# A change to a kernel

A Trainium2 kernel in raw Bass. Each change is traced through the code before it is run; then its result is given, and at the end why.

## The kernel

This version passes the check below. Parts that the changes do not touch are left out, as marked.

~~~python
from contextlib import ExitStack
import concourse.bass as bass
from concourse import mybir
FP32 = mybir.dt.float32
FP32R = mybir.dt.float32r
ALU = mybir.AluOpType
ACT = mybir.ActivationFunctionType
P = 128
B, N, D = 16, 512, 384
H = 8
DH = D // H
F = 1536
TT = N // P
KT = D // P
JT = F // P
LAST = B - 1
EPS_RMS = 1e-6
EPS_LN = 1e-5
BIG = 3.0e38
DMA = 16
def pieces_of_head(h):
    out, f, end = [], h * DH, (h + 1) * DH
    while f < end:
        t = f // P
        n = min(end, (t + 1) * P) - f
        out.append((t, f - t * P, f - h * DH, n))
        f += n
    return out
def heads_of_tile(t):
# ... lines 30 to 35 stand in the diff
SIDE = {0: ["k2"], 1: ["v0", "v1"], 2: ["v2", "v3"], 6: ["q0"], 8: ["k0"], 10: ["q1"], 12: ["k1"], 14: ["q2"]}
# ... lines 37 to 40 left out
SHARED_USES = [s for p in range(PAIRS) for s in ([f"pv{(p // 2 - 1) % H}"] if p % 2 else []) + SIDE.get(p, [])]
# ... lines 42 to 52 left out
def use_before(step, b):
    at = SHARED_USES.index(step)
# ... lines 55 to 65 left out
def pairs_of(b, p):
    if isinstance(b, int) and not 0 <= b + p // PAIRS < B:
        return []
    return [pair_at(b, p)]
def wait_past(eng, sem, value):
    if isinstance(value, int) and value <= 0:
        return
    eng.wait_ge(sem, value)
def wait_apart(eng, sem, value, passed):
    if isinstance(value, int):
        wait_past(eng, sem, value)
    else:
        eng.compute_val(value)
        eng.wait_ge(passed, 1)
        eng.wait_ge(sem, value)
class Shared:
    def __init__(self, nc, stack):
        def sb(name, shape, dt=FP32):
# ... lines 84 to 103 stand in the diff
            return ctx.enter_context(nc.sbuf_tensor(name, shape, dt))
        def pb(name, shape):
            return ctx.enter_context(nc.psum_tensor(name, shape, FP32))
        def sem(name):
            return ctx.enter_context(nc.semaphore(name))
# ... lines 109 to 116 left out
        v_s = sb("v_s", [P, TT, H, V_COLS], FP32R)
        adj_s = sb("adj_s", [P, TT, N])
        adj_first = sb("adj_first", [P, 2, N])
        probs = sb("probs", [P, 8, N])
        pT_hi = sb("pT_hi", [P, 2, TT, TT, P], FP32R)
        pT_lo = sb("pT_lo", [P, 2, TT, TT, P], FP32R)
# ... lines 123 to 134 stand in the diff
        w_loaded = {n: sem(f"w{n}_loaded") for n in "qkv"}
        consts_loaded = sem("consts_loaded")
        xT_loaded = sem("xT_loaded")
        adj_loaded = [sem(f"adj_loaded{i}") for i in range(2)]
        adj_first_loaded = sem("adj_first_loaded")
        zeroed = sem("zeroed")
        consts_ready = sem("consts_ready")
        w_step = sem("w_step")
        w_ready = {n: sem(f"w{n}_split") for n in "qkv"}
        xT_hi_done = sem("xT_hi_done")
# ... lines 145 to 147 left out
        proj_lo = sem("proj_lo")
        stacked = {n: [sem(f"{n}_stacked{t}") for t in range(KT)] for n in "qk"}
        v_ready = sem("v_ready")
        v_hi_done = sem("v_hi_done")
# ... lines 152 to 161 stand in the diff
        pv_ready = sem("pv_ready")
        ctx_staged = sem("ctx_staged")
        ctx_stored = [sem(f"ctx_stored{i}") for i in range(2)]
        bq_scaled = sem("bq_scaled")
# ... lines 166 to 172 stand in the diff
            return (TT * h + qt) % 8
        def pair_no(b, h, pair):
            return 2 * H * b + 2 * h + pair + 1
        def proj_at(kind, t):
            return PROJECTIONS.index(f"{kind}{t}")
        def proj_no(b, kind, t):
            return 2 * KT * b + proj_at(kind, t) + 1
# ... lines 180 to 185 left out
        def _(sp):
            def load_xT(b):
                sp.dma_start(xT_raw[:, :, :], xT[b].rearrange("(k p) n -> p k n", p=P)).then_inc(xT_loaded, DMA)
            def load_adj(tile, b, pair, loaded):
                rows = adj[b, 2 * pair * P:2 * (pair + 1) * P, :]
                sp.dma_start(tile, rows.rearrange("(t p) k -> p t k", p=P)).then_inc(loaded, DMA)
            def load_adj_pair(b, pair):
                wait_apart(sp, logits_ready, score_no(b - 1, H - 1, 2 * pair + 1), zeroed)
                load_adj(adj_s[:, 2 * pair:2 * pair + 2, :], b, pair, adj_loaded[pair])
            def stack_projection(b, kind, t, earlier):
                if not isinstance(earlier, int) or earlier >= 0:
                    wait_apart(sp, scores_ready, score_no(earlier, heads_of_tile(t)[-1], TT - 1), zeroed)
                wait_apart(sp, proj_lo, proj_no(b, kind, t), zeroed)
                sp.wait_ge(proj_hi, proj_hi_no(b, kind, t, len(PARTS_HI[kind])))
                for h in heads_of_tile(t):
                    for tile, src, dst, n in pieces_of_head(h):
                        if tile != t:
                            continue
                        for part, row in enumerate((dst, DH + dst)):
                            if kind == "q":
                                to = q_both[row:row + n, h, :, :]
                                part_of = stage[kind][src:src + n, part:part + 2, :]
                            else:
                                to, part_of = k_hl[row:row + n, h, :], stage[kind][src:src + n, part, :]
# ... lines 210 to 218 stand in the diff
                        sp.wait_ge(xT_split, KT * (b + 1))
                        load_xT(b + 1)
                    if p == 1 and not last:
                        wait_apart(sp, logits_ready, score_no(b, 0, 1), zeroed)
                        load_adj(adj_first[:, :, :], b + 1, 0, adj_first_loaded)
# ... lines 224 to 230 stand in the diff
                    for step, kind, t in steps_of(p - 1, b, "qk"):
                        of = batch_of(step, b)
                        stack_projection(of, kind, t, of - 1)
                    for of, h, _ in context_at(b, p):
                        store_context(of, h)
            wide = probs[:, :, :].rearrange("p a n -> p (a n)")
            for i, (n, w) in enumerate((("q", wq), ("k", wk), ("v", wv))):
                sp.dma_start(wide[:, i * KT * D:(i + 1) * KT * D].rearrange("p (k n) -> p k n", k=KT),
                             w.rearrange("(k p) n -> p k n", p=P)).then_inc(w_loaded[n], DMA)
                if n == "q":
                    load_xT(0)
# ... lines 242 to 248 stand in the diff
            sp.dma_start(wo_raw, wo.rearrange("(k p) d -> p k d", p=P)).then_inc(wo_loaded, DMA)
# ... lines 250 to 252 left out
            with sp.Fori(1, LAST) as b:
                batch(b)
# ... lines 255 to 282 stand in the diff
                               base=0, pattern=[[-1, P]], channel_multiplier=1).then_inc(consts_ready, 1)
# ... lines 284 to 286 left out
            pool.tensor_copy(shared.wo_hi[:, :, :], wo_raw).then_inc(wo_hi_done, 1)
# ... lines 288 to 295 stand in the diff
            batch(LAST, last=True)
        @block.scalar
        def _(act):
            def project_hi(b, kind, t, bank):
                act.wait_ge(proj_ready, proj_no(b, kind, t))
# ... lines 301 to 304 left out
                bias = bq_c if kind == "q" else bk_c
                nc.scalar.activation(stage[kind][:, 0, :], ps_g[bank][:, :], ACT.Identity,
                                     bias=bias[:, t:t + 1]).then_inc(proj_hi, 1)
# ... lines 308 to 311 left out
            def xT_high(b, k):
                act.wait_ge(xT_loaded, DMA * (b + 1))
                wait_past(act, v_ready, TT * b)
                nc.scalar.activation(xT_hi[:, k, :], xT_raw[:, k, :], ACT.Copy).then_inc(xT_hi_done, 1)
            def v_hi(b, kt):
                act.wait_ge(v_ready, TT * b + kt + 1)
                wait_past(act, pv_ready, H * b)
                nc.scalar.activation(v_s[:, kt, :, 0:DH],
                                     ps_g[shared_bank(f"v{kt}")][:, 0:D].rearrange("p (h d) -> p h d", h=H),
                                     ACT.Copy)\
# ... lines 322 to 331 stand in the diff
                nc.scalar.activation(pT_hi[:, h % 2, 2 * pair:2 * pair + 2, :, :],
                                     ps_t[pair][:, :, :].rearrange("p q (k i) -> p q k i", k=TT), ACT.Copy)\
# ... lines 334 to 343 stand in the diff
                    for of, h, pair in pairs_of(b, p + AHEAD):
                        exponent(of, h, 2 * pair)
                        exponent(of, h, 2 * pair + 1)
                    for of, h, _ in context_at(b, p):
                        stage_context(of, h)
                    for step, kind, t in steps_of(p, b, ("v", "q", "k")):
                        if kind == "v":
                            v_hi(b, t)
                        else:
                            project_hi(batch_of(step, b), kind, t, shared_bank(step))
                    if p in XT_AT and not last:
# ... lines 355 to 361 stand in the diff
                project_hi(0, step[0], int(step[1]), shared_bank(step, prologue=True))
            for step in PROLOGUE_USES[:-1]:
                prologue_hi(step)
            for p in range(AHEAD):
# ... lines 366 to 374 left out
        def _(dve):
            def project_lo(b, kind, t, bank):
                dve.wait_ge(proj_hi, proj_hi_no(b, kind, t, 1))
                bias = bq_c if kind == "q" else bk_c
                nc.vector.scalar_tensor_tensor(out=stage[kind][:, 1, :], in0=ps_g[bank][:, :],
                                               scalar=bias[:, t:t + 1], in1=stage[kind][:, 0, :].bitcast(FP32),
                                               op0=ALU.add, op1=ALU.subtract).then_inc(proj_lo, 1)
            def v_lo(b, kt):
                dve.wait_ge(v_hi_done, TT * b + kt + 1)
                nc.vector.tensor_tensor(v_s[:, kt, :, LO:V_COLS],
                                        ps_g[shared_bank(f"v{kt}")][:, 0:D].rearrange("p (h d) -> p h d", h=H),
                                        v_s[:, kt, :, 0:DH].bitcast(FP32), ALU.subtract).then_inc(v_lo_done, 1)
            def logits(b, h, pair):
                for qt in (2 * pair, 2 * pair + 1):
                    at = ring(h, qt)
                    rows = adj_first[:, qt, :] if h == 0 and pair == 0 else adj_s[:, qt, :]
                    wait_apart(dve, scores_ready, score_no(b, h, qt), consts_loaded)
                    if h == 0 and pair == 0:
                        wait_apart(dve, adj_first_loaded, DMA * (b + 1), consts_loaded)
                    elif h == 0 or h == 1 and pair == 0:
# ... lines 395 to 417 stand in the diff
                nc.vector.tensor_tensor(pT_lo[:, h % 2, s, :, :].rearrange("p q k i -> p (q k i)"),
# ... lines 419 to 437 stand in the diff
            steps = 0
            for i, n in enumerate("qkv"):
                w_raw = wide[:, i * KT * D:(i + 1) * KT * D]
                dve.wait_ge(w_loaded[n], DMA)
                if n == "q":
                    nc.vector.tensor_scalar(w_raw, w_raw, DH ** -0.5, None, ALU.mult).then_inc(w_step, 1)
# ... lines 444 to 447 left out
                steps += 1
# ... lines 449 to 455 stand in the diff
            dve.wait_ge(w_ready["v"], 1)
            def prologue_lo(step):
                project_lo(0, step[0], int(step[1]), shared_bank(step, prologue=True))
            for step in PROLOGUE_USES[:-1]:
# ... lines 460 to 474 stand in the diff
                user, of = use_before(step, b)
# ... lines 476 to 478 left out
                elif kind == "pv":
                    pe.wait_ge(ctx_staged, H * of + no + 1)
                else:
                    pe.wait_ge(proj_lo, proj_no(of, kind, no))
# ... lines 483 to 500 left out
            def scores(b, h, qt):
# ... lines 502 to 505 left out
                wait_past(pe, logits_ready, score_no(b, h, qt) - 2)
                toks = slice(qt * P, (qt + 1) * P)
                nc.tensor.matmul(ps_s[qt % 2][:, :], lhsT=q_both[:, h, 0, toks], rhs=k_hl[:, h, :],
                                 start=True, stop=False)
# ... lines 510 to 517 stand in the diff
                        last = nc.tensor.transpose(ps_t[pair][:, j, kt * P:(kt + 1) * P],
                                                   probs[:, ring(h, 2 * pair + j), kt * P:(kt + 1) * P],
                                                   ident[:, :])
                last.then_inc(transposed, 1)
            def attend(b, h):
                if h == 0:
                    pe.wait_ge(v_lo_done, TT * b + TT)
                pe.wait_ge(pT_lo_done, pair_no(b, h, 1))
# ... lines 526 to 532 left out
            def batch(b):
                for p in range(PAIRS):
                    for of, h, pair in pairs_of(b, p + AHEAD):
                        scores(of, h, 2 * pair)
                        scores(of, h, 2 * pair + 1)
                    transpose_probs(b, p // 2, p % 2)
                    for of, h, _ in context_at(b, p):
                        wait_for_bank(f"pv{h}", b)
                        attend(of, h)
                    for step, kind, t in steps_of(p, b, ("v", "q", "k")):
                        wait_for_bank(step, b)
                        if kind == "v":
                            project_v(t)
                        else:
                            of = batch_of(step, b)
                            if t == 0 and kind == "q":
                                pe.wait_ge(xT_split, KT * (of + 1))
                            project(kind, t, shared_bank(step))
            pe.wait_ge(consts_ready, 3)
            pe.wait_ge(xT_split, KT)
            def prologue_project(i):
                step = PROLOGUE_USES[i]
                pe.wait_ge(w_ready[step[0]], 1)
                if i >= 2:
                    pe.wait_ge(proj_lo, i - 1)
# ... lines 558 to 566 left out
            with pe.Fori(1, LAST) as b:
                batch(b)
# ... lines 569 to 575 stand in the diff
            return ctx.enter_context(nc.sbuf_tensor(name, shape, dt))
        def pb(name, shape):
            return ctx.enter_context(nc.psum_tensor(name, shape, FP32))
# ... lines 579 to 585 stand in the diff
        w2_lo = sb("w2_lo", [P, JT, D], FP32R)
        ctx_hi = sb("ctx_hi", [P, KT, N], FP32R)
        ctx_lo = sb("ctx_lo", [P, KT, N], FP32R)
        x1 = sb("x1", [P, TT, D])
        x1T_hi = sb("x1T_hi", [P, KT, N], FP32R)
        x1T_lo = sb("x1T_lo", [P, KT, N], FP32R)
        hidden = sb("hidden", [P, BUFS, N])
        h_hi = sb("h_hi", [P, JT, N], FP32R)
        h_lo = sb("h_lo", [P, JT, N], FP32R)
        y = sb("y", [P, TT, D])
# ... lines 596 to 601 stand in the diff
        gamma1_b = sb("gamma1_b", [P, D])
        alpha2_b = sb("alpha2_b", [P, D])
        gamma2_b = sb("gamma2_b", [P, D])
# ... lines 605 to 614 left out
        ps_x = [pb(f"ps_x{i}", [P, N]) for i in range(KT)]
        ps_y = [pb(f"ps_y{i}", [P, N]) for i in range(2)]
        chunk_loaded = [sem(f"chunk_loaded{i}") for i in range(6)]
        chunk_hi = sem("chunk_hi")
# ... lines 619 to 625 stand in the diff
        xbo_ready = sem("xbo_ready")
# ... lines 627 to 660 left out
        CHUNKS = []
        for k, buf in enumerate((y, z, hidden)):
            CHUNKS.append((flat(buf[:, :, :]), w1[k * P:(k + 1) * P, :], w1_hi[:, k, :], w1_lo[:, k, :]))
        for j, buf in zip(range(0, JT, JC), (y, z, z)):
# ... lines 665 to 673 left out
        def _(sp):
            def rows(ap):
                return ap.rearrange("(t p) d -> p t d", p=P)
            def load_chunk(i):
                if i in CHUNK_BEFORE:
                    sp.wait_ge(chunk_lo, CHUNK_BEFORE[i] + 1)
                buf, src, _, _ = CHUNKS[i]
                if len(src.shape) == 3:
                    buf = buf.rearrange("p (a b) -> p a b", b=src.shape[2])
# ... lines 683 to 690 left out
            def batch(b, first=False, two_more=True, last=False):
                if first:
                    sp.wait_ge(ctx_split, KT)
                    shared.load_context(sp, ctx_dram, 1)
                elif two_more:
                    wait_apart(sp, ctx_split, KT * (b + 2), consts_loaded)
                    shared.load_context(sp, ctx_dram, b + 2)
                if not first:
                    for t in (TT - 2, TT - 1):
                        store(b - 1, t)
                    wait_apart(sp, out_stored, DMA * TT * b, consts_loaded)
                    load_z_rows(b)
                if not last:
                    wait_apart(sp, xb2_ready, TT * (b + 1), consts_loaded)
                    wait_apart(sp, x1_transposed, KT * (b + 1), consts_loaded)
                    load_x1_rows(b + 1)
                if first:
                    load_chunk(5)
                    sp.wait_ge(chunk_lo, 6)
                    load_z_rows(b)
                    sp.wait_ge(ctx_split, KT * 2)
# ... lines 712 to 717 stand in the diff
                sp.dma_start(tile[:, :], vector.partition_broadcast(P)).then_inc(first_consts_loaded, DMA)
            load_chunk(1)
            load_chunk(2)
            sp.dma_start(b1_c[:, :], b1T).then_inc(consts_loaded, DMA)
            for tile, vector in ((b2_b, b2), (alpha2_b, alpha2), (gamma2_b, gamma2)):
                sp.dma_start(tile[:, :], vector.partition_broadcast(P)).then_inc(consts_loaded, DMA)
# ... lines 724 to 732 left out
            sp.wait_ge(out_stored, DMA * TT * B)
        @block.gpsimd
        def _(pool):
# ... lines 736 to 749 left out
            def add_bo(b):
                pool.wait_ge(x1_rows_loaded, DMA * (b + 1))
                for t in range(TT):
                    pool.tensor_tensor(x1[:, t, :], x1[:, t, :], bo_b[:, :], ALU.add).then_inc(xbo_ready, 1)
            def first_norm(b):
                def add_gamma(t):
                    pool.wait_ge(scaled1, TT * b + t + 1)
                    pool.tensor_tensor(x1[:, t, :], x1[:, t, :], gamma1_b[:, :], ALU.add).then_inc(x1_ready, 1)
# ... lines 758 to 762 left out
            def batch(b, first=False, two_more=True, last=False):
# ... lines 764 to 770 stand in the diff
                for t in range(TT):
                    pool.tensor_tensor(y[:, t, :], x1[:, t, :], b2_b[:, :], ALU.add).then_inc(xb2_ready, 1)
                if not last:
                    add_bo(b + 1)
                pool.wait_ge(z_rows_loaded, DMA * (b + 1))
                for t in range(TT):
                    pool.tensor_tensor(z[:, t, :], z[:, t, :], gamma2_b[:, :], ALU.add).then_inc(xg_ready, 1)
# ... lines 778 to 784 stand in the diff
                        inverse_std(b, t - 1)
            pool.memset(minus_half[:, :], -0.5).then_inc(consts_ready, 1)
            pool.memset(ident[:, :], 0.0).then_inc(consts_ready, 1)
            pool.wait_ge(consts_ready, 2)
            pool.affine_select(out=ident[:, :], in_=ident[:, :], compare_op=ALU.not_equal, fill=1.0,
                               base=0, pattern=[[-1, P]], channel_multiplier=1).then_inc(consts_ready, 1)
# ... lines 791 to 793 left out
            pool.wait_ge(consts_loaded, 4 * DMA)
# ... lines 795 to 799 left out
            inverse_std(LAST, TT - 1)
        @block.scalar
        def _(act):
            def split_chunk(i):
# ... lines 804 to 812 stand in the diff
                nc.scalar.activation(squares[n][:, :], rows[:, t, :], ACT.Square,
                                     accum_out=sum_sq[n][:, t:t + 1]).then_inc(squared, 1)
            def x1T_high(b, k):
                act.wait_ge(x1_transposed, KT * b + k + 1)
                wait_past(act, up_ready, JT * b)
                nc.scalar.activation(x1T_hi[:, k, :], ps_x[k][:, :], ACT.Copy).then_inc(x1T_hi_done, 1)
            def batch(b, first=False, two_more=True, last=False):
                for j in range(JT):
                    act.wait_ge(up_ready, JT * b + j + 1)
                    wait_past(act, h_lo_done, JT * b + j + 1 - BUFS)
                    nc.scalar.activation(hidden[:, j % BUFS, :], ps_h[j % BUFS][:, :], ACT.Silu,
                                         bias=b1_c[:, j:j + 1]).then_inc(hidden_ready, 1)
                    if j == 0:
                        wait_past(act, down_ready, TT * b)
                    act.wait_ge(hidden_ready, JT * b + j + 1)
                    nc.scalar.activation(h_hi[:, j, :], hidden[:, j % BUFS, :], ACT.Copy).then_inc(h_hi_done, 1)
                    if first and j in CHUNK_AT:
                        split_chunk(CHUNK_AT[j])
                    if first and j in CTX_AT:
                        context_high(1, CTX_AT[j])
                    if not last and j - 1 in WO_AT:
                        square(0, b + 1, WO_AT[j - 1], x1, resid1_ready, squared1)
                if not last:
                    square(0, b + 1, TT - 1, x1, resid1_ready, squared1)
                for t in range(TT):
                    square(1, b, t, y, resid2_ready, squared2)
                    if t == 1 and not last:
                        for k in range(KT):
                            x1T_high(b + 1, k)
# ... lines 842 to 847 stand in the diff
            for t in range(TT):
# ... lines 849 to 853 left out
            act.wait_ge(consts_loaded, 4 * DMA)
# ... lines 855 to 861 left out
        def _(dve):
            def split_chunk(i):
                buf, _, hi, lo = CHUNKS[i]
                dve.wait_ge(chunk_hi, i + 1)
# ... lines 866 to 873 stand in the diff
                nc.vector.tensor_tensor(x1[:, t, :], ps_x[t % 2][:, 0:D], x1[:, t, :], ALU.add)\
# ... lines 875 to 880 left out
            def x1T_low(b, k):
                dve.wait_ge(x1T_hi_done, KT * b + k + 1)
                nc.vector.tensor_tensor(x1T_lo[:, k, :], ps_x[k][:, :], x1T_hi[:, k, :].bitcast(FP32),
                                        ALU.subtract).then_inc(x1T_lo_done, 1)
# ... lines 885 to 889 left out
            def second_norm(b, t):
# ... lines 891 to 896 left out
                nc.vector.tensor_tensor(z[:, t, :], y[:, t, :], z[:, t, :], ALU.add).then_inc(summed, 1)
                dve.wait_ge(summed, TT * b + t + 1)
                nc.vector.bn_stats(stats[:, t, :], z[:, t, :]).then_inc(stats_done, 1)
                wait_apart(dve, stats_done, TT * b + t + 1, consts_loaded)
                nc.vector.bn_aggr(mean_var[:, t, :], stats[:, t, :]).then_inc(aggregated, 1)
            def finish(b, t):
                dve.wait_ge(inv_std_ready, TT * b + t + 1)
                nc.vector.tensor_scalar(z[:, t, :], z[:, t, :], mean_var[:, t, 0:1], inv_std[:, t:t + 1],
                                        ALU.subtract, ALU.mult).then_inc(out_ready, 1)
            def batch(b, first=False, two_more=True, last=False):
                for j in range(JT):
                    dve.wait_ge(h_hi_done, JT * b + j + 1)
                    nc.vector.tensor_tensor(h_lo[:, j, :], hidden[:, j % BUFS, :], h_hi[:, j, :].bitcast(FP32),
                                            ALU.subtract).then_inc(h_lo_done, 1)
                    if first and j in CHUNK_AT:
                        split_chunk(CHUNK_AT[j])
                    if j == 1 and not first:
                        second_norm(b - 1, TT - 1)
# ... lines 915 to 920 stand in the diff
                        first_residual(b + 1, WO_AT[j - 1])
                        if WO_AT[j - 1] > 0:
                            first_scale(b + 1, WO_AT[j - 1] - 1)
                if not last:
                    first_residual(b + 1, TT - 1)
                    first_scale(b + 1, TT - 2)
# ... lines 927 to 932 stand in the diff
                        finish(b, t - 2)
                    if t == 1 and not last:
                        for k in range(KT):
                            x1T_low(b + 1, k)
# ... lines 937 to 942 stand in the diff
# ... lines 943 to 952 left out
            dve.wait_ge(consts_loaded, 4 * DMA)
# ... lines 954 to 962 left out
        def _(pe):
# ... lines 964 to 988 left out
            def batch(b, first=False, two_more=True, last=False):
                pe.wait_ge(x1T_lo_done, KT * (b + 1))
                for j in range(JT):
                    wait_past(pe, hidden_ready, JT * b + j + 1 - BUFS)
                    cols = slice(j * P, (j + 1) * P)
                    three_passes(ps_h[j % BUFS][:, :],
                                 [((w1_hi[:, k, cols], w1_lo[:, k, cols]), (x1T_hi[:, k, :], x1T_lo[:, k, :]))
                                  for k in range(KT)], up_ready)
                    if not last and j in WO_AT:
                        if WO_AT[j] == 0:
                            pe.wait_ge(ctx_split, KT * (b + 2))
                        project_out(b + 1, WO_AT[j])
                if first:
                    pe.wait_ge(chunk_lo, len(CHUNKS))
                for t in range(TT):
                    wait_past(pe, resid2_ready, TT * b + t + 1 - 2)
                    toks = slice(t * P, (t + 1) * P)
                    n = 0
                    for j in range(JT):
                        if t == 0:
                            pe.wait_ge(h_lo_done, JT * b + j + 1)
                        for lhsT, rhs in ((h_hi[:, j, toks], w2_hi[:, j, :]), (h_hi[:, j, toks], w2_lo[:, j, :]),
                                          (h_lo[:, j, toks], w2_hi[:, j, :])):
                            end = nc.tensor.matmul(ps_y[t % 2][:, 0:D], lhsT=lhsT, rhs=rhs, start=(n == 0),
                                                   stop=(n == 3 * JT - 1))
                            n += 1
                    end.then_inc(down_ready, 1)
                    if t == 1 and not last:
                        transpose_x1(b + 1)
            pe.wait_ge(consts_ready, 3)
            pe.wait_ge(ctx_split, KT)
# ... lines 1020 to 1023 left out
            batch(0, first=True)
            with pe.Fori(1, LAST - 1) as b:
# ... lines 1026 to 1038 stand in the diff
    from concourse.bass_utils import run_bass_kernel_spmd as _run
    w = {name.removeprefix("L0_gnn_"): _np.asarray(a) for name, a in layer.items()}
# ... lines 1041 to 1051 stand in the diff
    arrays, args = {}, []
    for name, a in ins:
        arrays[f"in_{name}"] = _np.ascontiguousarray(a)
        args.append(nc.dram_tensor(f"in_{name}", a.shape, mybir.dt.from_np(a.dtype), kind="ExternalInput").ap())
# ... lines 1056 to 1059 left out
~~~

## The check

Each version is built for the chip and then run in the instruction-level simulator with its race detector on. The run must end, and the outputs must be finite and agree with the reference within bounds. A version can fail by a data race, a semaphore race, a deadlock, NaN or inf, wrong values, a read of memory that it has not written, or a refusal by the build. The simulator fills memory that was never written with NaN and refuses most reads of bytes that still belong to an earlier tile.

## Change 1, to the kernel above

~~~diff
--- before.py
+++ after.py
@@ -30,6 +30,9 @@
     return [h for h in range(H) if any(p[0] == t for p in pieces_of_head(h))]
 LO = 64
 V_COLS = LO + DH
+ROWS = 16
+assert H * ROWS == P and DH == KT * ROWS and LO == DH + ROWS
+CTX_PARTS = V_COLS // ROWS
 STACK_DMAS = [2 * len(heads_of_tile(t)) for t in range(KT)]
 PAIRS = 2 * H
 AHEAD = 3
@@ -84,20 +87,29 @@
             return stack.enter_context(nc.sbuf_tensor(name, shape, dt))
         self.wo_hi = sb("wo_hi", [P, KT, D], FP32R)
         self.wo_lo = sb("wo_lo", [P, KT, D], FP32R)
-        self.ctx_a = sb("ctx_a", [P, KT, N])
-        self.ctx_b = sb("ctx_b", [P, KT, N])
+        self.ctx_raw = sb("ctx_raw", [P, CTX_PARTS, N])
+        self.inv_sum = sb("inv_sum", [P, N])
         self.ctx_loaded = stack.enter_context(nc.semaphore("ctx_loaded"))
-        self.ctx_summed = stack.enter_context(nc.semaphore("ctx_summed"))
+        self.sum_inverted = stack.enter_context(nc.semaphore("sum_inverted"))
+        self.ctx_added = stack.enter_context(nc.semaphore("ctx_added"))
+        self.ctx_divided = stack.enter_context(nc.semaphore("ctx_divided"))
     def load_context(self, sp, ctx_dram, b):
-        for part, buf in enumerate((self.ctx_a, self.ctx_b)):
-            sp.dma_start(buf[:, :, :], ctx_dram[b, part].rearrange("(k p) n -> p k n", p=P))\
-              .then_inc(self.ctx_loaded, DMA)
-    def sum_context(self, pool, b):
-        pool.wait_ge(self.ctx_loaded, 2 * DMA * (b + 1))
+        sp.dma_start(self.ctx_raw[:, :, :], ctx_dram[b]).then_inc(self.ctx_loaded, DMA)
+    def invert_sums(self, nc, dve, b):
+        dve.wait_ge(self.ctx_loaded, DMA * (b + 1))
+        wait_past(dve, self.ctx_divided, KT * b)
+        nc.vector.reciprocal(self.inv_sum[:, :], self.ctx_raw[:, KT, :]).then_inc(self.sum_inverted, 1)
+    def divide_context(self, pool, b):
+        pool.wait_ge(self.ctx_loaded, DMA * (b + 1))
         for k in range(KT):
-            pool.tensor_tensor(self.ctx_a[:, k, :], self.ctx_a[:, k, :], self.ctx_b[:, k, :], ALU.add)\
-                .then_inc(self.ctx_summed, 1)
-def attention_phase(nc, shared, xT, adj, wq, bqT, wk, bkT, wv, bv, wo, ctx_dram):
+            pool.tensor_tensor(self.ctx_raw[:, k, :], self.ctx_raw[:, k, :], self.ctx_raw[:, KT + 1 + k, :], ALU.add)\
+                .then_inc(self.ctx_added, 1)
+        pool.wait_ge(self.sum_inverted, b + 1)
+        for k in range(KT):
+            pool.wait_ge(self.ctx_added, KT * b + k + 1)
+            pool.tensor_tensor(self.ctx_raw[:, k, :], self.ctx_raw[:, k, :], self.inv_sum[:, :], ALU.mult)\
+                .then_inc(self.ctx_divided, 1)
+def attention_phase(nc, shared, xT, adj, wq, bqT, wk, bkT, wv, wo, ctx_dram):
     ctx = ExitStack()
     with ctx:
         def sb(name, shape, dt=FP32):
@@ -123,12 +135,8 @@
         ctx_stage = sb("ctx_stage", [P, 2, N])
         bq_c = sb("bq_c", [P, KT])
         bk_c = sb("bk_c", [P, KT])
-        bv_c = sb("bv_c", [P, H])
         ident = sb("ident", [P, P])
-        row_max = sb("row_max", [P, 2 * TT])
         neg_max = sb("neg_max", [P, 2 * TT])
-        row_sum = sb("row_sum", [P, 2 * TT])
-        inv_sum = sb("inv_sum", [P, 2 * TT])
         ps_s = [pb(f"ps_s{i}", [P, N]) for i in range(2)]
         ps_t = [pb(f"ps_t{i}", [P, 2, N]) for i in range(2)]
         ps_g = [pb(f"ps_g{i}", [P, N]) for i in range(2)]
@@ -137,7 +145,6 @@
         xT_loaded = sem("xT_loaded")
         adj_loaded = [sem(f"adj_loaded{i}") for i in range(2)]
         adj_first_loaded = sem("adj_first_loaded")
-        zeroed = sem("zeroed")
         consts_ready = sem("consts_ready")
         w_step = sem("w_step")
         w_ready = {n: sem(f"w{n}_split") for n in "qkv"}
@@ -152,10 +159,7 @@
         v_lo_done = sem("v_lo_done")
         scores_ready = sem("scores_ready")
         logits_ready = sem("logits_ready")
-        neg_max_ready = sem("neg_max_ready")
         exp_done = sem("exp_done")
-        inv_done = sem("inv_done")
-        probs_ready = [sem(f"probs_ready{i}") for i in range(2)]
         transposed = sem("transposed")
         pT_hi_done = sem("pT_hi_done")
         pT_lo_done = sem("pT_lo_done")
@@ -166,7 +170,7 @@
         wo_loaded = sem("wo_loaded")
         wo_hi_done = sem("wo_hi_done")
         wo_split = sem("wo_split")
-        wo_raw = shared.ctx_a[:, :, 0:D]
+        wo_raw = shared.ctx_raw[:, 0:KT, 0:D]
         def score_no(b, h, qt):
             return H * TT * b + TT * h + qt + 1
         def ring(h, qt):
@@ -190,12 +194,12 @@
                 rows = adj[b, 2 * pair * P:2 * (pair + 1) * P, :]
                 sp.dma_start(tile, rows.rearrange("(t p) k -> p t k", p=P)).then_inc(loaded, DMA)
             def load_adj_pair(b, pair):
-                wait_apart(sp, logits_ready, score_no(b - 1, H - 1, 2 * pair + 1), zeroed)
+                wait_apart(sp, logits_ready, score_no(b - 1, H - 1, 2 * pair + 1), consts_loaded)
                 load_adj(adj_s[:, 2 * pair:2 * pair + 2, :], b, pair, adj_loaded[pair])
             def stack_projection(b, kind, t, earlier):
                 if not isinstance(earlier, int) or earlier >= 0:
-                    wait_apart(sp, scores_ready, score_no(earlier, heads_of_tile(t)[-1], TT - 1), zeroed)
-                wait_apart(sp, proj_lo, proj_no(b, kind, t), zeroed)
+                    wait_apart(sp, scores_ready, score_no(earlier, heads_of_tile(t)[-1], TT - 1), consts_loaded)
+                wait_apart(sp, proj_lo, proj_no(b, kind, t), consts_loaded)
                 sp.wait_ge(proj_hi, proj_hi_no(b, kind, t, len(PARTS_HI[kind])))
                 for h in heads_of_tile(t):
                     for tile, src, dst, n in pieces_of_head(h):
@@ -210,21 +214,20 @@
                             sp.dma_start(to.bitcast(FP32), part_of.bitcast(FP32)).then_inc(stacked[kind][t], DMA)
             def store_context(b, h):
                 sp.wait_ge(ctx_staged, H * b + h + 1)
-                for part, row in enumerate((0, LO)):
-                    sp.dma_start(ctx_dram[b, part, h * DH:(h + 1) * DH, :],
-                                 ctx_stage[row:row + DH, h % 2, :]).then_inc(ctx_stored[h % 2], DMA)
+                sp.dma_start(ctx_dram[b, h * ROWS:(h + 1) * ROWS, :, :].rearrange("r k n -> k r n"),
+                             ctx_stage[0:V_COLS, h % 2, :]).then_inc(ctx_stored[h % 2], DMA)
             def batch(b, last=False):
                 for p in range(PAIRS):
                     if p == 0 and not last:
                         sp.wait_ge(xT_split, KT * (b + 1))
                         load_xT(b + 1)
                     if p == 1 and not last:
-                        wait_apart(sp, logits_ready, score_no(b, 0, 1), zeroed)
+                        wait_apart(sp, logits_ready, score_no(b, 0, 1), consts_loaded)
                         load_adj(adj_first[:, :, :], b + 1, 0, adj_first_loaded)
                     if p == 1 and last:
                         sp.wait_ge(wo_split, 1)
                         for par in range(2):
-                            sp.wait_ge(ctx_stored[par], 2 * DMA * H // 2)
+                            sp.wait_ge(ctx_stored[par], DMA * H // 2)
                         shared.load_context(sp, ctx_dram, 0)
                     if p in (11, 12) and not last:
                         load_adj_pair(b + 1, p - 11)
@@ -241,8 +244,6 @@
                     load_xT(0)
                     sp.dma_start(bq_c[:, :], bqT).then_inc(consts_loaded, DMA)
                     sp.dma_start(bk_c[:, :], bkT).then_inc(consts_loaded, DMA)
-            sp.wait_ge(zeroed, 1)
-            sp.dma_start(bv_c[0:DH, :], bv).then_inc(consts_loaded, DMA)
             load_adj(adj_first[:, :, :], 0, 0, adj_first_loaded)
             load_adj(adj_s[:, 2:4, :], 0, 1, adj_loaded[1])
             load_adj(adj_s[:, 0:2, :], 0, 0, adj_loaded[0])
@@ -255,28 +256,20 @@
             batch(LAST, last=True)
             store_context(LAST, H - 1)
             for par in range(2):
-                sp.wait_ge(ctx_stored[par], 2 * DMA * B * H // 2)
+                sp.wait_ge(ctx_stored[par], DMA * B * H // 2)
         @block.gpsimd
         def _(pool):
             def xT_low(b, k):
                 wait_apart(pool, xT_hi_done, KT * b + k + 1, consts_ready)
                 pool.tensor_tensor(xT_lo[:, k, :], xT_raw[:, k, :], xT_hi[:, k, :].bitcast(FP32),
                                    ALU.subtract).then_inc(xT_split, 1)
-            def normalise(b, h, pair):
-                at = ring(h, 2 * pair + 1)
-                wait_apart(pool, inv_done, pair_no(b, h, pair), consts_ready)
-                pool.tensor_scalar(probs[:, at, :], probs[:, at, :], inv_sum[:, at:at + 1], None,
-                                   ALU.mult).then_inc(probs_ready[1], 1)
             def batch(b, last=False):
                 for p in range(PAIRS):
-                    for pair in pairs_of(b, p + AHEAD - 1):
-                        normalise(*pair)
                     if p in XT_AT and not last:
                         xT_low(b + 1, p - XT_AT[0])
                     if p == 6 and last:
-                        shared.sum_context(pool, 0)
-            pool.memset(bv_c[:, :], 0.0).then_inc(zeroed, 1)
-            pool.memset(v_s[:, :, :, DH:LO].bitcast(FP32), 0.0).then_inc(consts_ready, 1)
+                        shared.divide_context(pool, 0)
+            pool.memset(v_s[:, :, :, DH:LO].bitcast(FP32), 1.0).then_inc(consts_ready, 1)
             pool.memset(ident[:, :], 0.0).then_inc(consts_ready, 1)
             pool.wait_ge(consts_ready, 2)
             pool.affine_select(out=ident[:, :], in_=ident[:, :], compare_op=ALU.not_equal, fill=1.0,
@@ -288,8 +281,6 @@
             pool.wait_ge(wo_hi_done, 1)
             pool.tensor_tensor(shared.wo_lo[:, :, :], wo_raw, shared.wo_hi[:, :, :].bitcast(FP32), ALU.subtract)\
                 .then_inc(wo_split, 1)
-            for p in range(AHEAD - 1):
-                normalise(0, p // 2, p % 2)
             batch(0)
             with pool.Fori(1, LAST) as b:
                 batch(b)
@@ -322,10 +313,9 @@
                   .then_inc(v_hi_done, 1)
             def exponent(b, h, qt):
                 at = ring(h, qt)
-                act.wait_ge(neg_max_ready, pair_no(b, h, qt // 2))
-                nc.scalar.activation(probs[:, at, :], probs[:, at, :], ACT.Exp,
-                                     bias=neg_max[:, at:at + 1], accum_out=row_sum[:, at:at + 1])\
-                  .then_inc(exp_done, 1)
+                wait_apart(act, logits_ready, score_no(b, h, qt), consts_ready)
+                nc.scalar.activation(probs[:, at, :], probs[:, at, :], ACT.Exp, scale=-1.0,
+                                     bias=neg_max[:, at:at + 1]).then_inc(exp_done, 1)
             def pT_high(b, h, pair):
                 act.wait_ge(transposed, pair_no(b, h, pair))
                 wait_past(act, pv_ready, H * b + h - 1)
@@ -334,10 +324,10 @@
                   .then_inc(pT_hi_done, 1)
             def stage_context(b, h):
                 act.wait_ge(pv_ready, H * b + h + 1)
-                wait_past(act, ctx_stored[h % 2], 2 * DMA * (H // 2 * b + h // 2))
+                wait_past(act, ctx_stored[h % 2], DMA * (H // 2 * b + h // 2))
                 bank = shared_bank(f"pv{h}")
-                nc.scalar.activation(ctx_stage[0:V_COLS, h % 2, :], ps_g[bank][0:V_COLS, :], ACT.Identity,
-                                     bias=bv_c[0:V_COLS, h:h + 1]).then_inc(ctx_staged, 1)
+                nc.scalar.activation(ctx_stage[0:V_COLS, h % 2, :], ps_g[bank][0:V_COLS, :], ACT.Copy)\
+                  .then_inc(ctx_staged, 1)
             def batch(b, last=False):
                 for p in range(PAIRS):
                     pT_high(b, p // 2, p % 2)
@@ -355,7 +345,7 @@
                         xT_high(b + 1, p - XT_AT[0])
             for k in range(KT):
                 xT_high(0, k)
-            act.wait_ge(consts_loaded, 3 * DMA)
+            act.wait_ge(consts_loaded, 2 * DMA)
             act.wait_ge(consts_ready, 3)
             act.wait_ge(bq_scaled, 1)
             def prologue_hi(step):
@@ -395,23 +385,9 @@
                         wait_apart(dve, adj_loaded[pair], DMA * (b + 1), consts_loaded)
                     wait_apart(dve, transposed, pair_no(b, h, pair) - 4, consts_loaded)
                     nc.vector.tensor_tensor_reduce(out=probs[:, at, :], in0=ps_s[qt % 2][:, :],
-                                                   in1=rows, scale=1.0, scalar=-BIG,
-                                                   op0=ALU.add, op1=ALU.max,
-                                                   accum_out=row_max[:, at:at + 1]).then_inc(logits_ready, 1)
-            def negate_max(b, h, pair):
-                at = ring(h, 2 * pair)
-                dve.wait_ge(logits_ready, score_no(b, h, 2 * pair + 1))
-                nc.vector.tensor_scalar(neg_max[:, at:at + 2], row_max[:, at:at + 2], -1.0, None, ALU.mult)\
-                    .then_inc(neg_max_ready, 1)
-            def invert_sum(b, h, pair):
-                at = ring(h, 2 * pair)
-                dve.wait_ge(exp_done, score_no(b, h, 2 * pair + 1))
-                nc.vector.reciprocal(inv_sum[:, at:at + 2], row_sum[:, at:at + 2]).then_inc(inv_done, 1)
-            def normalise(b, h, pair):
-                at = ring(h, 2 * pair)
-                dve.wait_ge(inv_done, pair_no(b, h, pair))
-                nc.vector.tensor_scalar(probs[:, at, :], probs[:, at, :], inv_sum[:, at:at + 1], None,
-                                        ALU.mult).then_inc(probs_ready[0], 1)
+                                                   in1=rows, scale=-1.0, scalar=BIG,
+                                                   op0=ALU.add, op1=ALU.min,
+                                                   accum_out=neg_max[:, at:at + 1]).then_inc(logits_ready, 1)
             def pT_low(b, h, pair):
                 dve.wait_ge(pT_hi_done, pair_no(b, h, pair))
                 s = slice(2 * pair, 2 * pair + 2)
@@ -419,19 +395,15 @@
                                         ps_t[pair][:, :, :].rearrange("p q n -> p (q n)"),
                                         pT_hi[:, h % 2, s, :, :].rearrange("p q k i -> p (q k i)").bitcast(FP32),
                                         ALU.subtract).then_inc(pT_lo_done, 1)
-            def batch(b):
+            def batch(b, last=False):
                 for p in range(PAIRS):
                     for ahead in pairs_of(b, p + AHEAD):
                         logits(*ahead)
-                    for pair in pairs_of(b, p + AHEAD - 1):
-                        invert_sum(*pair)
-                    for ahead in pairs_of(b, p + AHEAD):
-                        negate_max(*ahead)
                     for step, kind, t in steps_of(p - 1, b, "qk"):
                         project_lo(batch_of(step, b), kind, t, shared_bank(step))
                     pT_low(b, p // 2, p % 2)
-                    for pair in pairs_of(b, p + AHEAD - 1):
-                        normalise(*pair)
+                    if p == 6 and last:
+                        shared.invert_sums(nc, dve, 0)
                     for _, _, kt in steps_of(p, b, "v"):
                         v_lo(b, kt)
             wide = probs[:, :, :].rearrange("p a n -> p (a n)")
@@ -449,7 +421,7 @@
                 dve.wait_ge(w_step, steps)
                 nc.vector.tensor_tensor(lo, w_raw, hi.bitcast(FP32), ALU.subtract).then_inc(w_ready[n], 1)
                 if n == "k":
-                    dve.wait_ge(consts_loaded, 3 * DMA)
+                    dve.wait_ge(consts_loaded, 2 * DMA)
                     nc.vector.tensor_scalar(bq_c[:, :], bq_c[:, :], DH ** -0.5, None, ALU.mult)\
                         .then_inc(bq_scaled, 1)
             dve.wait_ge(bq_scaled, 1)
@@ -460,15 +432,11 @@
                 prologue_lo(step)
             for p in range(AHEAD):
                 logits(0, p // 2, p % 2)
-                negate_max(0, p // 2, p % 2)
-                if p > 0:
-                    invert_sum(0, (p - 1) // 2, (p - 1) % 2)
-                    normalise(0, (p - 1) // 2, (p - 1) % 2)
             prologue_lo(PROLOGUE_USES[-1])
             batch(0)
             with dve.Fori(1, LAST) as b:
                 batch(b)
-            batch(LAST)
+            batch(LAST, last=True)
         @block.tensor
         def _(pe):
             def wait_for_bank(step, b):
@@ -510,8 +478,7 @@
                 nc.tensor.matmul(ps_s[qt % 2][:, :], lhsT=q_both[:, h, 1, toks], rhs=k_hl[:, h, :],
                                  start=False, stop=True).then_inc(scores_ready, 1)
             def transpose_probs(b, h, pair):
-                for i in range(2):
-                    pe.wait_ge(probs_ready[i], pair_no(b, h, pair))
+                pe.wait_ge(exp_done, score_no(b, h, 2 * pair + 1))
                 wait_past(pe, pT_lo_done, pair_no(b, h, pair) - 2)
                 for j in range(2):
                     for kt in range(TT):
@@ -569,7 +536,7 @@
             batch(LAST)
             wait_for_bank("pv7", B)
             attend(LAST, H - 1)
-def feed_forward_phase(nc, shared, x, ctx_dram, bo, w1, b1T, w2, b2, alpha1, gamma1, alpha2, gamma2, out):
+def feed_forward_phase(nc, shared, x, ctx_dram, bvT, bo, w1, b1T, w2, b2, alpha1, gamma1, alpha2, gamma2, out):
     ctx = ExitStack()
     with ctx:
         def sb(name, shape, dt=FP32):
@@ -579,7 +546,7 @@
         def sem(name):
             return ctx.enter_context(nc.semaphore(name))
         BUFS = 3
-        wo_hi, wo_lo, ctx_a = shared.wo_hi, shared.wo_lo, shared.ctx_a
+        wo_hi, wo_lo, ctx_raw = shared.wo_hi, shared.wo_lo, shared.ctx_raw
         w1_hi = sb("w1_hi", [P, KT, F], FP32R)
         w1_lo = sb("w1_lo", [P, KT, F], FP32R)
         w2_hi = sb("w2_hi", [P, JT, D], FP32R)
@@ -596,6 +563,7 @@
         z = sb("z", [P, TT, D])
         squares = [sb(f"squares{i}", [P, D], mybir.dt.bfloat16) for i in range(2)]
         b1_c = sb("b1_c", [P, JT])
+        bv_c = sb("bv_c", [P, KT])
         bo_b = sb("bo_b", [P, D])
         b2_b = sb("b2_b", [P, D])
         alpha1_b = sb("alpha1_b", [P, D])
@@ -619,7 +587,8 @@
         chunk_lo = sem("chunk_lo")
         consts_loaded = sem("consts2_loaded")
         consts_ready = sem("consts2_ready")
-        ctx_summed = shared.ctx_summed
+        ctx_divided = shared.ctx_divided
+        bv_loaded = sem("bv_loaded")
         ctx_hi_done = sem("ctx_hi_done")
         ctx_split = sem("ctx_split")
         x1_rows_loaded = sem("x1_rows_loaded")
@@ -712,6 +681,7 @@
                     shared.load_context(sp, ctx_dram, 2)
                 for t in (0, 1):
                     store(b, t)
+            sp.dma_start(bv_c[:, :], bvT).then_inc(bv_loaded, DMA)
             load_x1_rows(0)
             load_chunk(0)
             for tile, vector in ((bo_b, bo), (alpha1_b, alpha1), (gamma1_b, gamma1)):
@@ -764,7 +734,7 @@
                 if not first:
                     inverse_std(b - 1, TT - 1)
                 if first:
-                    shared.sum_context(pool, 1)
+                    shared.divide_context(pool, 1)
                     pool.wait_ge(chunk_lo, W1_CHUNKS + 1)
                 else:
                     pool.wait_ge(summed, TT * b)
@@ -778,7 +748,7 @@
                 if not last:
                     first_norm(b + 1)
                 if two_more:
-                    shared.sum_context(pool, b + 2)
+                    shared.divide_context(pool, b + 2)
                 for t in range(TT):
                     power(1, b, t, squared2, mean2_ready, rms2_ready)
                     if t > 0:
@@ -804,9 +774,10 @@
                 act.wait_ge(chunk_loaded[i], DMA)
                 nc.scalar.activation(CHUNKS[i][2], CHUNKS[i][0], ACT.Copy).then_inc(chunk_hi, 1)
             def context_high(b, k):
-                act.wait_ge(ctx_summed, KT * b + k + 1)
+                act.wait_ge(ctx_divided, KT * b + k + 1)
                 wait_past(act, wo_ready, TT * b)
-                nc.scalar.activation(ctx_hi[:, k, :], ctx_a[:, k, :], ACT.Copy).then_inc(ctx_hi_done, 1)
+                nc.scalar.activation(ctx_hi[:, k, :], ctx_raw[:, k, :], ACT.Identity,
+                                     bias=bv_c[:, k:k + 1]).then_inc(ctx_hi_done, 1)
             def square(n, b, t, rows, ready, squared):
                 act.wait_ge(ready, TT * b + t + 1)
                 wait_past(act, squared, TT * b + t)
@@ -842,6 +813,7 @@
                         if two_more:
                             for k in range(KT):
                                 context_high(b + 2, k)
+            act.wait_ge(bv_loaded, DMA)
             for k in range(KT):
                 context_high(0, k)
             split_chunk(0)
@@ -866,8 +838,9 @@
                 nc.vector.tensor_tensor(lo, buf, hi.bitcast(FP32), ALU.subtract).then_inc(chunk_lo, 1)
             def context_low(b, k):
                 dve.wait_ge(ctx_hi_done, KT * b + k + 1)
-                nc.vector.tensor_tensor(ctx_lo[:, k, :], ctx_a[:, k, :], ctx_hi[:, k, :].bitcast(FP32),
-                                        ALU.subtract).then_inc(ctx_split, 1)
+                nc.vector.scalar_tensor_tensor(out=ctx_lo[:, k, :], in0=ctx_raw[:, k, :], scalar=bv_c[:, k:k + 1],
+                                               in1=ctx_hi[:, k, :].bitcast(FP32), op0=ALU.add, op1=ALU.subtract)\
+                    .then_inc(ctx_split, 1)
             def first_residual(b, t):
                 dve.wait_ge(wo_ready, TT * b + t + 1)
                 dve.wait_ge(xbo_ready, TT * b + t + 1)
@@ -915,6 +888,8 @@
                         finish(b - 1, TT - 2)
                     if j == 3 and not first:
                         finish(b - 1, TT - 1)
+                    if first and j == 1:
+                        shared.invert_sums(nc, dve, 1)
                     if first and j in CTX_AT:
                         context_low(1, CTX_AT[j])
                     if not last and j - 1 in WO_AT:
@@ -927,6 +902,8 @@
                     first_scale(b + 1, TT - 1)
                 for t in range(TT):
                     second_residual(b, t)
+                    if t == 0 and two_more:
+                        shared.invert_sums(nc, dve, b + 2)
                     if t >= 1:
                         second_norm(b, t - 1)
                     if t >= 2:
@@ -937,6 +914,7 @@
                     if t >= 2 and two_more:
                         for k in (0, 1) if t == 2 else (2,):
                             context_low(b + 2, k)
+            dve.wait_ge(bv_loaded, DMA)
             for k in range(KT):
                 context_low(0, k)
             split_chunk(0)
@@ -1026,13 +1004,13 @@
                 batch(b)
             batch(LAST - 1, two_more=False)
             batch(LAST, two_more=False, last=True)
-def transformer_layer(nc, x, xT, adj, wq, bqT, wk, bkT, wv, bv, wo, bo, w1, b1T, w2, b2,
+def transformer_layer(nc, x, xT, adj, wq, bqT, wk, bkT, wv, bvT, wo, bo, w1, b1T, w2, b2,
                       alpha1, gamma1, alpha2, gamma2, out):
-    ctx_dram = nc.dram_tensor("ctx_dram", (B, 2, D, N), FP32, kind="Internal").ap()
+    ctx_dram = nc.dram_tensor("ctx_dram", (B, P, CTX_PARTS, N), FP32, kind="Internal").ap()
     with ExitStack() as stack:
         shared = Shared(nc, stack)
-        attention_phase(nc, shared, xT, adj, wq, bqT, wk, bkT, wv, bv, wo, ctx_dram)
-        feed_forward_phase(nc, shared, x, ctx_dram, bo, w1, b1T, w2, b2, alpha1, gamma1, alpha2, gamma2, out)
+        attention_phase(nc, shared, xT, adj, wq, bqT, wk, bkT, wv, wo, ctx_dram)
+        feed_forward_phase(nc, shared, x, ctx_dram, bvT, bo, w1, b1T, w2, b2, alpha1, gamma1, alpha2, gamma2, out)
 def kernel(x, adj, **layer):
     import numpy as _np
     import concourse.bacc as _bacc
@@ -1041,11 +1019,14 @@
     x = _np.asarray(x)
     def per_partition(v, tiles):
         return v.reshape(tiles, -1).T
+    def by_rows(v):
+        heads = v.reshape(H, KT, ROWS, -1)
+        return heads.transpose(1, 0, 2, 3).reshape(v.shape)
     ins = [("x", x), ("xT", x.transpose(0, 2, 1)), ("adj", _np.asarray(adj)),
            ("wq", w["wq"]), ("bqT", per_partition(w["bq"], KT)),
            ("wk", w["wk"]), ("bkT", per_partition(w["bk"], KT)),
-           ("wv", w["wv"]), ("bv", per_partition(w["bv"], H)),
-           ("wo", w["wo"]), ("bo", w["bo"]), ("w1", w["w1"]), ("b1T", per_partition(w["b1"], JT)),
+           ("wv", w["wv"]), ("bvT", by_rows(w["bv"]).reshape(KT, P).T),
+           ("wo", by_rows(w["wo"])), ("bo", w["bo"]), ("w1", w["w1"]), ("b1T", per_partition(w["b1"], JT)),
            ("w2", w["w2"]), ("b2", w["b2"]), ("alpha1", w["alpha1"]), ("gamma1", w["gamma1"]),
            ("alpha2", w["alpha2"]), ("gamma2", w["gamma2"])]
     nc = _bacc.Bacc("TRN2", target_bir_lowering=False, num_devices=1)
~~~

### Trace

1. Hunks in order.
- ROWS = 16 and CTX_PARTS = 112/16 = 7 are added.
- `Shared`: `ctx_a`/`ctx_b` become `ctx_raw` [128,7,512] and `inv_sum` [128,512]. `sum_inverted`, `ctx_added`, `ctx_divided` are new.
- Attention tiles `bv_c`, `row_max`, `row_sum`, small `inv_sum` go, as do `zeroed`, `neg_max_ready`, `inv_done`, `probs_ready`. `wo_raw` moves to `ctx_raw[:, 0:KT, 0:D]`.
- sp: `passed` becomes `consts_loaded`; one store per head; stored counts halve; the bv load goes.
- pool: `normalise` goes, the gap columns of `v_s` become 1.0, `divide_context` is called.
- act: `exponent` uses scale -1; `stage_context` is a plain Copy; 2*DMA consts.
- dve: logits negated with a min accumulator; `invert_sums(0)` at p == 6.
- pe: transpose waits on `exp_done`.
- Feed-forward: `bv_c`, `bv_loaded`, biased `context_high`/`context_low`, `invert_sums` at j == 1 and t == 0.
- Host: `by_rows` on bv and wo; `ctx_dram` is (16,128,7,512).

2. Softmax arithmetic. The reduce gives probs = -(s+adj), and `accum_out` = min(BIG, all of them) = -max, in `neg_max`. Then Exp(-1*probs + neg_max) = exp(s+adj-max). No normalisation follows. `exponent` waits `logits_ready >= score_no`, the increment of the very instruction writing both operands. The old `negate_max` read the accumulator behind that same semaphore. The sign is right.

3. Can dve overwrite a `neg_max` or probs slot still being read? The ring has 8 slots, i.e. 4 pairs. `logits` waits `transposed >= pair_no - 4`. `transposed` for a pair follows pe's `exp_done >= score_no(b, h, 2*pair+1)`, so both exponents of that pair have completed. For pair 5, `transposed` ≥ 1 covers pair 1, slots 0 and 1. The removed `probs_ready` waits are replaced by `exp_done`, and act issues exponents in order. Closed.

4. Denominator. `v_s` columns 0:48 are hi, 48:64 ones, 64:112 lo. Rows 48..63 of the pv result hold the sum of probabilities, provided the unseen matmuls take all V_COLS; the stage uses V_COLS. pe waits `consts_ready` 3 before anything, covering the memset. The memset columns do not overlap `v_hi`/`v_lo`.

5. Layout. Stage row 16k+r of head h goes to `ctx_dram[b, 16h+r, k]`. Loaded, partition 16h+r holds k = 0..2 hi, 3 the sum, 4..6 lo. `divide_context` adds index 3+1+k to k, and the reciprocal reads index 3: consistent. Host: feature 48h+16k+r goes to 128k+16h+r through `transpose(1,0,2,3)`; wo rows and `bvT` follow the same order. Since normalised weights sum to one, bias after division is correct.

6. The store's operands: [7,16,512] on the DRAM side after `rearrange`, [112,512] on the SBUF side. Would this be refused or mis-addressed? Both hold 57344 elements in the same row-major order. The SBUF side keeps partitions in dim 0, as the Trainium skill's DMA page requires; the irregular stepping is on DRAM only, where that page permits it. Whether the builder insists on equal shapes is not stated by the Trainium skill; other DMAs in the kernel have matching shapes. This stays an open risk.

7. Stored counts. One DMA per head, 4 per parity per batch. Head h waits 16*(4b + h//2): b=0,h=2 needs 16, b=1,h=0 needs 64, b=15,h=7 needs 16*63. sp's final wait is 16*16*8//2 = 1024 = 64 stores of 16 per parity. Each head waits for its predecessor on the parity, so one DMA is in flight per semaphore and counts cannot mix.

8. sp's `wait_ge(consts_loaded, 1)` could be met by bq or bk: a semaphore race? It only runs with register values, hence inside the loop. By then sp has waited on `proj_hi`, produced by act after `consts_loaded >= 32`. Both increments are ordered before it. Closed. `consts_loaded` is 2*DMA in both waiters, matching two remaining loads.

9. Shared buffer life. For batch 0, sp waits `wo_split` and all batch-0 stores, then loads; dve and pool at p == 6 wait `ctx_loaded` 16. wo's last reader is pool, which issues `wo_split`. For n = b+2, sp waits `ctx_split >= 3(b+2)`, after act and dve read `ctx_raw`. The sum part was read before `sum_inverted`, itself before the divisions, so all readers precede. `inv_sum` rewriting waits `ctx_divided >= KT*n`, all earlier multiplies. pool's multiply waits its own add through `ctx_added`. No unordered pair.

10. Deadlock? First feed-forward batch: pool stops in `divide_context(1)` until dve reaches j == 1; dve needs `h_hi_done` 2, from pe and act on batch-0 x1T, already normalised by pool in its prologue. `invert_sums(1)` precedes `context_low(1, ...)` in the body of the j loop. A `CTX_AT` key of 0 would block; that constant is not printed. Steady state: dve inverts at t == 0 before `second_norm`, needing only sp's load at the batch start and older divisions; pool then proceeds to `power`. With b = 0 sp loads context 2 after `ctx_split` 6, reached in the j loop. b = 13 is the last with `two_more`, loading 15. No cycle shown.

11. Space. Attention: shared 25600, `v_s` 14336, adj 12288, probs 16384, pT 32768, xT three 18432, weights 27648, stage 10240, `q_both` 32768, `k_hl` 16384, `ctx_stage` 4096, ident 512, small 56: 211512 bytes, with unseen shapes inferred from use. The limit is about 208 KiB (about 212,800 bytes), so it fits by about 1,300 bytes. Feed-forward comes to about 209000 and fits too.

12. New operands: reciprocal, `scalar_tensor_tensor` and pool `tensor_tensor` all use SBUF fp32; Copy reads PSUM on act. pool touches no PSUM. `bv_c` is awaited by act and dve through `bv_loaded` 16. Nothing reads an unwritten byte.

13. Weighing: arithmetic, layout, counts and ordering agree. The riskiest new access is the rewrite of `ctx_raw`/`inv_sum` for the next batch, closed by `ctx_split` and `wait_past(dve, self.ctx_divided, KT * b)`. Remaining doubts are the unequal DMA shapes, the narrow space margin and `CTX_AT`. The forecast is a pass.

Verdict before the run: it passes the check (chance of passing: 75 in 100).

### Result

The version passed the check. It also gave the right result on a Trainium2 chip.

## Why change 1 passed

A near version deadlocked:

~~~text
DeadlockException: Deadlock detected!
simulate(): machine quiescent with 14 timeline(s) still parked — deadlock:
  The program has branches, so an instruction said to be still to come may never run.
  Core 0: SP is stuck at I-59 (DMACopy, kernel.py:196): zeroed (Sem112) is 0 and must be >= 1. Nothing found on this core adds to it.
  Core 0: ACT is stuck at I-523 (Activation, kernel.py:299): q_stacked0 (Sem123) is 0 and must be >= 96. SP I-65 (DMACopy, kernel.py:215) would add 16, but comes 5 instructions after I-59, where SP is stuck; 17 more instructions would add 
~~~

From that version to this one:

~~~diff
--- before.py
+++ after.py
@@ -146,5 +146,4 @@
         adj_loaded = [sem(f"adj_loaded{i}") for i in range(2)]
         adj_first_loaded = sem("adj_first_loaded")
-        zeroed = sem("zeroed")
         consts_ready = sem("consts_ready")
         w_step = sem("w_step")
@@ -196,10 +195,10 @@
                 sp.dma_start(tile, rows.rearrange("(t p) k -> p t k", p=P)).then_inc(loaded, DMA)
             def load_adj_pair(b, pair):
-                wait_apart(sp, logits_ready, score_no(b - 1, H - 1, 2 * pair + 1), zeroed)
+                wait_apart(sp, logits_ready, score_no(b - 1, H - 1, 2 * pair + 1), consts_loaded)
                 load_adj(adj_s[:, 2 * pair:2 * pair + 2, :], b, pair, adj_loaded[pair])
             def stack_projection(b, kind, t, earlier):
                 if not isinstance(earlier, int) or earlier >= 0:
-                    wait_apart(sp, scores_ready, score_no(earlier, heads_of_tile(t)[-1], TT - 1), zeroed)
-                wait_apart(sp, proj_lo, proj_no(b, kind, t), zeroed)
+                    wait_apart(sp, scores_ready, score_no(earlier, heads_of_tile(t)[-1], TT - 1), consts_loaded)
+                wait_apart(sp, proj_lo, proj_no(b, kind, t), consts_loaded)
                 sp.wait_ge(proj_hi, proj_hi_no(b, kind, t, len(PARTS_HI[kind])))
                 for h in heads_of_tile(t):
@@ -224,5 +223,5 @@
                         load_xT(b + 1)
                     if p == 1 and not last:
-                        wait_apart(sp, logits_ready, score_no(b, 0, 1), zeroed)
+                        wait_apart(sp, logits_ready, score_no(b, 0, 1), consts_loaded)
                         load_adj(adj_first[:, :, :], b + 1, 0, adj_first_loaded)
                     if p == 1 and last:
@@ -246,5 +245,4 @@
                     sp.dma_start(bq_c[:, :], bqT).then_inc(consts_loaded, DMA)
                     sp.dma_start(bk_c[:, :], bkT).then_inc(consts_loaded, DMA)
-            sp.wait_ge(zeroed, 1)
             load_adj(adj_first[:, :, :], 0, 0, adj_first_loaded)
             load_adj(adj_s[:, 2:4, :], 0, 1, adj_loaded[1])
~~~

The result holds because the change takes away every increment of `zeroed` together with every wait on it. The only increment was `pool.memset(bv_c[:, :], 0.0).then_inc(zeroed, 1)`, which goes with attention's `bv_c`.

The near version kept the semaphore and its waits. Its message says `zeroed` is 0, must be at least 1, and that nothing found on the core adds to it. SP sits at I-59, the DMA copy in `load_adj`. That is likely the first load behind `sp.wait_ge(zeroed, 1)`, which the near version keeps from the kernel above and this version drops. ACT's wait for `q_stacked0` at 96 follows from it: 16 times the 6 stacking DMAs of tile 0, which SP issues later.

This version drops that wait and passes `consts_loaded` to `wait_apart` as the already-met semaphore. Two DMAs, for `bq_c` and `bk_c`, still raise it to 32. The register form runs only inside the loop. By then SP has waited on `proj_hi`, which ACT raises after `act.wait_ge(consts_loaded, 2 * DMA)`, so `wait_ge(passed, 1)` is met by ordered increments.

The rule comes from the message and the code: a wait whose increment has gone can be met by nothing.

The trace in hindsight. The forecast was right. Step 8 decided it: it asked what meets `wait_ge(passed, 1)` after the change and closed it with `proj_hi`, raised only after `consts_loaded` is 32. It did not name the removed `sp.wait_ge(zeroed, 1)` there, though step 1 lists `zeroed` as gone.

The sums recount: 211512 bytes in attention against about 212,800, about 209000 in feed-forward, 1024 for the last `ctx_stored` wait, 57344 elements on both sides of the store.

The pass settles the doors left open: the unequal shapes of the store in step 6, the narrow space in step 11, and the unprinted `CTX_AT` in step 10. Step 4 leaned on unseen matmuls, step 10 on pool's unprinted prologue, and step 11 on inferred shapes.

To carry over. When a change deletes an instruction that raises a semaphore, look for every remaining wait on that semaphore, including its use as an already-met argument of a helper. For the replacement, confirm that its increments are ordered before each such wait.
